# A change to a kernel

A Trainium2 kernel in raw Bass. Each change is traced through the code before it is run; then its result is given, and at the end why.

## The inputs

The reference program's inputs, by name, type and shape:

~~~text
x: float32 [16, 64, 256]
ctx_512: float32 [16, 64, 64]
L0_xattn_Wq: float32 [2048, 256]
L0_xattn_w_kc_q: float32 [16, 128, 192]
L0_xattn_w_kc_kv: float32 [16, 128, 64]
L0_xattn_W_qr: float32 [16, 192, 64]
L0_xattn_W_kr: float32 [16, 64, 64]
L0_xattn_Wo: float32 [256, 2048]
L0_ffn_router_w: float32 [16, 256]
L0_ffn_expert_bias: float32 [16]
L0_ffn_gate_proj: float32 [16, 256, 224]
L0_ffn_up_proj: float32 [16, 256, 224]
L0_ffn_down_proj: float32 [16, 224, 256]
~~~

## The kernel

This version passes the check below. Parts that the changes do not touch are left out, as marked.

~~~python
import math
from contextlib import ExitStack
import numpy as np
import concourse.bass as bass
from concourse import mybir
F32 = mybir.dt.float32
F16 = mybir.dt.float16
I32 = mybir.dt.int32
U32 = mybir.dt.uint32
ALU = mybir.AluOpType
ACT = mybir.ActivationFunctionType
AX = mybir.AxisListType
P = 128
B, S, D = 16, 64, 256
L, DC = 64, 64
H, K, CQ, R = 16, 128, 192, 64
E, F, TOPK = 16, 224, 4
T = B * S // P
IC = D // P
FH = F // 2
NP = H // 2
EPS = 1e-5
HALVES = (slice(0, 64), slice(64, 128))
XR = D + E + 1
CAP = B * S + P
ROWS = E * CAP
PH = 8
SEEN = 5
NT = (B * S * TOPK + PH * P - E) // P + E
UN = 8
NA = 4
BEHIND = 2
XB = 3
SURE = B * S * TOPK // P // UN
NG = -(-(NT + 1) // UN)
NOWHERE = 8192
C_IDN, C_ROPE_C, C_ROPE_S, C_HALF, C_IOTA, C_STEP, C_UPTO, C_G, C_GP, C_FLOOR, C_BASE, C_TRC, C_TRI, C_END = (
    int(v) for v in np.cumsum([0, P, DC, DC, 2, E, E * T, E * E, 1, 1, E, E, E, P]))
def build(nc, x, ctxd, const, wqrp, wkrb, kcqT_a, kcqp_b, wq, kckv, woT, rwT, bias, wgu, wd, out):
    with ExitStack() as es:
        def sb(name, shape, dt=F32):
            return es.enter_context(nc.sbuf_tensor(name, shape, dt))
        def sem(name):
            return es.enter_context(nc.semaphore(name))
        X = sb("X", [P, T, D])
        XNF = sb("XNF", [P, UN * XR])
        XN = XNF[:, 0:T * D].rearrange("p (t i) -> p t i", t=T)
        XNT = sb("XNT", [P, IC, T * P])
        KVD = sb("KVD", [P, B, DC])
        CN = sb("CN", [P, C_END])
        IDN = CN[:, C_IDN:C_IDN + P]
        RC = CN[:, C_ROPE_C:C_ROPE_C + DC]
        RS = CN[:, C_ROPE_S:C_ROPE_S + DC]
        HALF = CN[:, C_HALF:C_HALF + 2]
        IOTA = CN[:, C_IOTA:C_IOTA + E]
        STEP = CN[:, C_STEP:C_STEP + E * T].rearrange("p (e t) -> p e t", e=E)
        UPTO = CN[:, C_UPTO:C_UPTO + E * E].rearrange("p (e f) -> p e f", e=E)
        GCOL = CN[:, C_G:C_G + 1]
        GROW = CN[:, C_GP:C_GP + 1]
        FLOOR = CN[:, C_FLOOR:C_FLOOR + E]
        BASE = CN[:, C_BASE:C_BASE + E]
        TRC = CN[:, C_TRC:C_TRC + E]
        KR = sb("KR", [P, B, DC])
        KVT = sb("KVT", [P, B, L])
        QREG = sb("QREG", [P, H * CQ])
        WQR = QREG[:, NP * CQ:].rearrange("p (q c) -> p q c", q=NP)
        WKR = sb("WKR", [P, NP, P])
        WORK = sb("WORK", [P, 2 * H * K])
        KCA = WORK[:, 0:H * K].rearrange("p (h k) -> p h k", h=H)
        KCB = WORK[:, H * K:H * K + NP * K].rearrange("p (q k) -> p q k", q=NP)
        KT1 = WORK[:, H * K + NP * K:].rearrange("p (b d) -> p b d", d=DC)
        STAGE = sb("STAGE", [P, 2 * H * D])
        WQ = STAGE[:, 0:H * D].rearrange("p (h i) -> p h i", h=H)
        WO = STAGE[:, H * D:].rearrange("p (h i) -> p h i", h=H)
        WD = STAGE[0:FH, :].rearrange("p (e c i) -> p e c i", e=E, c=2)
        KCKV = sb("KCKV", [P, H, DC])
        CA = sb("CA", [P, H, DC])
        CB = sb("CB", [P, NP, 2, DC])
        EK = sb("EK", [P, H, DC])
        M = sb("M", [P, IC, H, DC])
        N = sb("N", [P, NP, D])
        GQ = QREG[:, 0:NP * P].rearrange("p (q n) -> p q n", q=NP)
        PR = WORK[:, 0:1024].rearrange("p (b q l) -> p b q l", b=2, q=NP)
        PT = WORK[:, 1024:2048].rearrange("p (b n) -> p b n", b=2)
        CT = WORK[:, 2048:3072].rearrange("p (q n) -> p q n", q=NP)
        NM = sb("NM", [P, 2, NP])
        SM = sb("SM", [P, 2, NP])
        RI = sb("RI", [P, 2, NP])
        ST6 = sb("ST6", [P, T, 6])
        MV = sb("MV", [P, T, 2])
        VE = sb("VE", [P, T])
        RSTD = sb("RSTD", [P, T])
# ... lines 93 to 96 left out
        MH = sb("MH", [P, 1])
        XE = sb("XE", [P, XB, XR])
        PADR = sb("PADR", [P, XR])
        XN2C = sb("XN2C", [P, IC, P])
        RW = sb("RW", [P, IC, E])
        BI = sb("BI", [P, E])
        LG = sb("LG", [P, E])
# ... lines 104 to 109 left out
        NAT = sb("NAT", [P, TOPK])
        S4 = sb("S4", [P, 1])
        R4 = sb("R4", [P, 1])
        OH = sb("OH", [P, TOPK, E])
        OW = sb("OW", [P, TOPK, E])
        OR = sb("OR", [P, TOPK, E])
        MT = sb("MT", [P, E], F16)
        TRI = sb("TRI", [P, P], F16)
        ONES = sb("ONES", [P, P], F16)
        RUN = sb("RUN", [P, E])
        RK = sb("RK", [P, E])
        PLACE = sb("PLACE", [P, XB, TOPK], I32)
        CMP = sb("CMP", [P, E, T])
        TE = sb("TE", [P, E])
        TR = sb("TR", [P, E])
        CUM = sb("CUM", [P, E, E])
        CS = sb("CS", [P, E])
        CI = sb("CI", [P, E])
        FL = sb("FL", [P, 3, E])
        EG = sb("EG", [P, 3])
        QE = sb("QE", [P, E])
        DQ = sb("DQ", [P, E])
        EXPG = sb("EXPG", [P, 1])
        NEXT = sb("NEXT", [P, 1])
        FROM = sb("FROM", [P, 1])
        BACK = sb("BACK", [P, P])
        MASK = sb("MASK", [P, P])
        DUMMY = sb("DUMMY", [P, 1])
        TAB = sb("TAB", [1, P], I32)
        TABR = sb("TABR", [1, P], I32)
        DIFF = sb("DIFF", [1, P])
        TABN = sb("TABN", [1, P], I32)
        IDX = sb("IDX", [P, UN], U32)
        XG = XNF[:, :].rearrange("p (u i) -> p u i", u=UN)
        XGT = XNT[:, 0, 0:2 * IC * P].rearrange("p (t c n) -> p t c n", t=2, c=IC)
        YW = WORK[:, 0:UN * D].rearrange("p (u i) -> p u i", u=UN)
        WC = sb("WC", [P, UN])
        ZERO = sb("ZERO", [P, D])
        WGU = sb("WGU", [P, E, IC, 2 * F])
        SG = WORK[:, 3072:3072 + 2 * F].rearrange("p (b f) -> p b f", b=2)
        AC = WORK[:, 3584:3584 + 2 * F].rearrange("p (b f) -> p b f", b=2)
        ACT_T = CA[0:FH, :, :].rearrange("p h d -> p (h d)")[:, 0:4 * P].rearrange("p (b c n) -> p b c n", b=2, c=2)
        bank = [es.enter_context(nc.psum_tensor(f"bank{i}", [P, 512], F32)) for i in range(8)]
        ld = {n: sem(f"ld_{n}") for n in ("x0", "x1", "kv", "const", "qr0", "qr1", "kc0", "kc1", "wq0", "wq1", "wq2", "wq3",
                                          "kckv", "wo0", "wo1", "router", "wgu", "wd")}
        setup = sem("setup")
        ln_stats, ln_aggr, ln_eps, ln_rstd, ln_done = (sem(n) for n in ("ln_stats", "ln_aggr", "ln_eps", "ln_rstd", "ln_done"))
        ropa, ropc = sem("rope_products"), sem("rope_done")
# ... lines 158 to 165 left out
        rcp_done, norm_done = sem("rcp_done"), sem("norm_done")
        pt_done, pt_evac = sem("pt_done"), sem("pt_evac")
        ctx_done, ctx_evac = sem("ctx_done"), sem("ctx_evac")
        out_done, x1_done = sem("out_done"), sem("x1_done")
        l2_stats, l2_aggr, l2_eps, l2_rstd, l2_done = (sem(n) for n in ("l2_stats", "l2_aggr", "l2_eps", "l2_rstd", "l2_done"))
        xt2_done, xt2_evac = sem("xt2_done"), sem("xt2_evac")
        rk_read, place_done, tok_done = sem("rk_read"), sem("place_done"), sem("tok_done")
        sent = [sem(f"sent{k}") for k in range(XB)]
        padded, mask_ready, floored = sem("padded"), sem("mask_ready"), sem("floored")
        warm, news_step, news_ready = sem("silu_table"), sem("news_step"), sem("news_ready")
        lg_done, lg_read, rt = sem("lg_done"), sem("lg_read"), sem("router_step")
        top_exp, xtra, wt_done = sem("top_exp"), sem("weights_step"), sem("weights_done")
        casts, mt_done, rk_done, rk = sem("casts"), sem("mt_done"), sem("rk_done"), sem("rank_step")
        tb, tab_done, tab_ready = sem("table_step"), sem("tab_done"), sem("tab_ready")
        x1_stored = sem("x1_stored")
        idx_ready, gathered = sem("idx_ready"), [sem(f"gathered{k}") for k in range(UN)]
        xg_done, xg_evac = sem("xg_done"), sem("xg_evac")
        scaled, added = sem("scaled"), [sem(f"added{k}") for k in range(NA)]
        gu_done, silu_done, act_done = sem("gu_done"), sem("silu_done"), sem("act_done")
        at_done, at_evac = sem("at_done"), sem("at_evac")
        y_done, wc_done = sem("y_done"), sem("wc_done")
        rows = nc.dram_tensor("rows", (ROWS + P, XR), F32, kind="Internal").ap()
        def nth_gather(q, j):
            return 16 * (q + j // UN + 1)
        def nth_add(q, j):
            return 16 * (UN // NA * q + j // NA + 1)
        def no_tile(t):
            return isinstance(t, int) and not 0 <= t < T
        def outside(g):
            return isinstance(g, int) and g < 0
        def first_rows(engine, g, n):
            _, e = nc.values_load_multi_w_load_instructions(
                TABR[0:1, bass.ds(g, n)], engines=(engine,), min_val=0, max_val=ROWS,
                skip_runtime_bounds_check_because="the table is made of minima with the number of rows")
            return list(e)
        def experts(engine, g, n, least=0, most=E - 1):
            _, e = nc.values_load_multi_w_load_instructions(
                TAB[0:1, bass.ds(g, n)], engines=(engine,), min_val=least, max_val=most,
                skip_runtime_bounds_check_because="the table is made of minima with E - 1 and of a count of tiles")
            return list(e)
        def tiles_used(engine):
            return experts(engine, P - 1, 1, B * S * TOPK // P, NT)[0]
        def positive(n):
            return not isinstance(n, int) or n > 0
        def news(engine, g, n):
            _, w = nc.values_load_multi_w_load_instructions(
                TABN[0:1, bass.ds(g, n)], engines=(engine,), min_val=0, max_val=16,
                skip_runtime_bounds_check_because="the table is made of comparisons, times 16")
            return [v & 16 for v in w]
        block = es.enter_context(nc.Block())
        @block.sync
        def _(sp):
            def part(dst, src, g, n):
                h = slice(n * g, n * g + n)
                return sp.dma_start(dst[:, h, :], src[:, h, :])
            for g in range(2):
                part(WQR, wqrp, g, 4).then_inc(ld[f"qr{g}"], 16)
            for g in range(2):
                part(KCA, kcqT_a, g, 8).then_inc(ld[f"kc{g}"], 16)
                part(KCB, kcqp_b, g, 4).then_inc(ld[f"kc{g}"], 16)
            for g in range(4):
                part(WQ, wq, g, 4).then_inc(ld[f"wq{g}"], 16)
            sp.dma_start(KCKV[:, :, :], kckv).then_inc(ld["kckv"], 16)
            for g in range(2):
                part(WO, woT, g, 8).then_inc(ld[f"wo{g}"], 16)
            sp.dma_start(RW[:, :, :], rwT).then_inc(ld["router"], 16)
            sp.dma_start(BI[:, :], bias).then_inc(ld["router"], 16)
            sp.wait_ge(setup, 5)
            sp.dma_start(rows[0:ROWS, :].rearrange("(e c) i -> c e i", c=CAP)[0:P, :, :],
                         PADR[:, :].unsqueeze(1).to_broadcast([P, E, XR])).then_inc(padded, 16)
            sp.dma_start(rows[ROWS:ROWS + P, :], PADR[:, :]).then_inc(padded, 16)
            sp.dma_start(WGU[:, :, :, :], wgu).then_inc(ld["wgu"], 16)
            sp.wait_ge(m_done, 4)
            sp.wait_ge(n_done, 4)
            sp.dma_start(WD, wd).then_inc(ld["wd"], 16)
            def store(t):
                sp.wait_ge(x1_done, t + 1)
                sp.dma_start(out[t * P:(t + 1) * P, :], X[:, t, :]).then_inc(x1_stored, 16)
            def scattered(n):
                for k in range(XB):
                    sp.wait_ge(sent[k], 16 * TOPK * len(range(k, n, XB)))
            def load(q, j, row):
                g = UN * q + j
                k = j % UN
                if positive(g - UN + 1):
                    sp.wait_ge(xg_done, g - UN + 1)
                    sp.wait_ge(wc_done, g - UN + 1)
                    sp.wait_ge(idx_ready, g - UN + 1)
                sp.dma_start(XG[:, k, :], rows[bass.ds(row, P), :]).then_inc(gathered[k], 16)
            def steps(q, ks):
                for k, row in zip(ks, first_rows(mybir.EngineType.SP, UN * q + ks[0] + 1, len(ks))):
                    load(q, k + 1, row)
# ... lines 258 to 262 left out
            store(T - 1)
            sp.wait_ge(tab_ready, 4)
            used = tiles_used(mybir.EngineType.SP)
            row = first_rows(mybir.EngineType.SP, PH, 1)[0]
            scattered(T)
            load(PH // UN, 0, row)
            with sp.Fori(PH // UN, SURE) as q:
                steps(q, range(UN))
            with sp.Fori(SURE, NG) as q:
                with sp.If(used > UN * q):
                    for k in range(UN):
                        with sp.If(used > UN * q + k):
                            steps(q, (k,))
            for n in range(UN * SURE, NT + 1):
                with sp.If(used == n):
                    for g in range(n - NA, n):
                        sp.wait_ge(added[g % NA], nth_add(0, g))
        @block.gpsimd
        def _(gp):
            gp.memset(ZERO[:, :], 0.0).then_inc(setup, 1)
            gp.memset(MH[:, :], -0.5).then_inc(setup, 1)
            gp.memset(CB[:, :, :, :], 0.0).then_inc(cb_zero, 1)
            gp.memset(NAT[:, :], math.e).then_inc(setup, 1)
            gp.memset(PADR[:, 0:D + E], 0.0).then_inc(setup, 1)
            gp.memset(PADR[:, D + E:XR], float(NOWHERE)).then_inc(setup, 1)
            gp.wait_ge(setup, 2)
            for u in range(2):
                gp.wait_ge(ln_eps, u + 1)
                h = slice(T // 2 * u, T // 2 * (u + 1))
                gp.tensor_tensor(RSTD[:, h], VE[:, h], MH[:, :].to_broadcast([P, T // 2]), ALU.pow).then_inc(ln_rstd, 1)
            gp.wait_ge(ld["kv"], 16)
            gp.wait_ge(ld["const"], 16)
            hd = DC // 2
            for lo in (0, hd):
                src = hd - lo
                gp.tensor_tensor(KT1[:, :, lo:lo + hd], KVD[:, :, src:src + hd],
                                 RS[:, lo:lo + hd].unsqueeze(1).to_broadcast([P, B, hd]), ALU.mult).then_inc(ropa, 1)
            gp.wait_ge(ropc, 1)
            def rstd2(t):
                if no_tile(t):
                    return
                gp.wait_ge(l2_eps, t + 1)
                gp.tensor_tensor(RSTD2[:, :], VE2[:, :], MH[:, :], ALU.pow).then_inc(l2_rstd, 1)
            def top(t):
                if no_tile(t):
                    return
                gp.wait_ge(setup, 5)
                gp.wait_ge(rt, 6 * t + 2)
                if positive(t):
                    gp.wait_ge(xtra, 4 * t)
                gp.tensor_tensor(X4[:, :], NAT[:, :], D4[:, :], ALU.pow).then_inc(top_exp, 1)
            def place(t, ks=range(TOPK)):
                if no_tile(t):
                    return
                if t == 0:
                    gp.wait_ge(padded, 32)
                gp.wait_ge(l2_done, t + 1)
                gp.wait_ge(wt_done, t + 1)
                gp.wait_ge(place_done, t + 1)
                for k in ks:
                    gp.indirect_dma_start(out=rows, out_offset=bass.IndirectOffsetOnAxis(ap=PLACE[:, t % XB, k:k + 1], axis=0),
                                          in_=XE[:, t % XB, :], in_offset=None).then_inc(sent[t % XB], 16)
            for i in range(1, T):
                top(i - 2)
                rstd2(i - 1)
                place(i - 2)
            top(T - 2)
            rstd2(T - 1)
            place(T - 2, range(0, TOPK // 2))
            top(T - 1)
            place(T - 2, range(TOPK // 2, TOPK))
            place(T - 1)
            gp.wait_ge(x1_stored, 16 * T)
            def met(*waits):
                waits = [(s, n if isinstance(n, int) else gp.to_reg(n)) for s, n in waits if positive(n)]
                gp.wait_ge(x1_stored, 16 * T)
                for s, n in waits:
                    gp.wait_ge(s, n)
            def add(q, k, new):
                g = UN * q + k
                met((scaled, g + 1), (idx_ready, g + 1), (added[k % NA], nth_add(q, k - NA)),
                    *((added[(k - i) % NA], nth_add(q, k - i) - 16 + new) for i in range(1, NA) if not outside(g - i)))
                gp.indirect_dma_start(out=out, out_offset=bass.IndirectOffsetOnAxis(ap=IDX[:, k:k + 1], axis=0),
                                      in_=YW[:, k, :], in_offset=None, bounds_check=B * S - 1, oob_is_err=False,
                                      compute_op=ALU.add).then_inc(added[k % NA], 16)
            for k in range(PH):
                add(0, k, 16)
            gp.wait_ge(tab_ready, 4)
            gp.wait_ge(news_ready, 1)
            used = tiles_used(mybir.EngineType.Pool)
            def steps(q, ks):
                for k, new in zip(ks, news(mybir.EngineType.Pool, UN * q + ks[0], len(ks))):
                    add(q, k, new)
            with gp.Fori(PH // UN, SURE) as q:
                steps(q, range(UN))
            with gp.Fori(SURE, NG) as q:
                with gp.If(used > UN * q):
                    for k in range(UN):
                        with gp.If(used > UN * q + k):
                            steps(q, (k,))
        @block.scalar
        def _(act):
            def evac(dst, src):
                return act.activation(dst, src, ACT.Copy)
            def part(dst, src, g, n):
                h = slice(n * g, n * g + n)
                return act.dma_start(dst[:, h, :], src[:, h, :])
            for g in range(2):
                part(WKR, wkrb, g, 4).then_inc(ld[f"qr{g}"], 16)
            for g in range(2):
                part(X, x, g, 4).then_inc(ld[f"x{g}"], 16)
            act.dma_start(CN[:, :], const).then_inc(ld["const"], 16)
            act.dma_start(KVD[:, :, :], ctxd).then_inc(ld["kv"], 16)
            def rotated(g):
                act.wait_ge(c_done, g + 1)
                evac(CA[:, 4 * g:4 * g + 4, :], bank[g][:, 0:256].rearrange("p (h d) -> p h d", h=4)).then_inc(c_evac, 1)
                act.wait_ge(cb_zero, 1)
                for u, lo in enumerate(HALVES):
                    evac(CB[lo, 2 * g:2 * g + 2, u, :],
                         bank[g][lo, 2 * P:2 * P + 2 * DC].rearrange("p (q d) -> p q d", q=2)).then_inc(c_evac, 1)
            def compressed(g):
                act.wait_ge(ek_done, g + 1)
                evac(EK[:, 4 * g:4 * g + 4, :],
                     bank[4 + g][:, 0:256].rearrange("p (h d) -> p h d", h=4)).then_inc(ek_evac, 1)
            def absorbed(g):
                act.wait_ge(m_done, g + 1)
                evac(M[:, :, 4 * g:4 * g + 4, :],
                     bank[g][:, :].rearrange("p (c h d) -> p c h d", c=IC, h=4)).then_inc(m_evac, 1)
            def inputs(g):
                act.wait_ge(xt_done, g + 1)
                evac(XNT[:, :, 2 * g * P:(2 * g + 2) * P],
                     bank[4 + g][:, :].rearrange("p (c n) -> p c n", c=IC)).then_inc(xt_evac, 1)
# ... lines 395 to 398 left out
            for g in range(4):
                absorbed(g)
                inputs(g)
            act.wait_ge(setup, 2)
            def queries(t, g):
                if no_tile(t):
                    return
                act.wait_ge(g_done, 2 * t + g + 1)
                if positive(t):
                    act.wait_ge(s_done, 2 * t)
                evac(GQ[:, 4 * g:4 * g + 4, :], bank[g][:, :].rearrange("p (q n) -> p q n", q=4)).then_inc(g_evac, 1)
            def exp(t, b):
                if no_tile(t):
                    return
                act.wait_ge(max_done, 2 * t + b + 1)
                if positive(t):
                    act.wait_ge(pt_done, 2 * t + b - 1)
                for q in range(NP):
                    to = q if b == 0 else q ^ 1
                    act.activation(PR[:, b, to, :], bank[2 + b][:, q * L:(q + 1) * L], ACT.Exp, bias=NM[:, b, q:q + 1],
                                   accum_out=SM[:, b, to:to + 1]).then_inc(exp_done, 1)
            def pt(t, b):
                if no_tile(t):
                    return
                act.wait_ge(pt_done, 2 * t + b + 1)
                if positive(t):
                    act.wait_ge(ctx_done, 2 * t)
                evac(PT[:, b, :], bank[2 + b][:, :]).then_inc(pt_evac, 1)
# ... lines 427 to 436 left out
            def xt2(t):
                if no_tile(t):
                    return
                act.wait_ge(xt2_done, t + 1)
                if positive(t):
                    act.wait_ge(lg_done, t)
                evac(XN2C[:, :, :], bank[7][:, 0:D].rearrange("p (c n) -> p c n", c=IC)).then_inc(xt2_evac, 1)
            def step(i):
# ... lines 445 to 448 left out
                if i == T - 1:
                    act.wait_ge(setup, 5)
                    act.activation(DUMMY[:, :], PADR[:, 0:1], ACT.Silu).then_inc(warm, 1)
                queries(i + 1, 0)
                pt(i, 1)
# ... lines 454 to 459 left out
            for i in range(T):
                step(i)
            def index(q, j):
                g = UN * q + j
                if outside(g):
                    return
                act.wait_ge(gathered[j % UN], nth_gather(q, j))
                n = nth_add(q, j - UN)
                if positive(n):
                    act.wait_ge(added[j % NA], n)
                if isinstance(g, int) and g < PH:
                    act.activation(IDX[:, j % UN:j % UN + 1], XG[:, j % UN, D + E:XR], ACT.Copy).then_inc(idx_ready, 1)
                    return
                act.activation(IDX[:, j % UN:j % UN + 1], MASK[:, bass.ds(g, 1)], ACT.Identity,
                               bias=XG[:, j % UN, D + E:XR]).then_inc(idx_ready, 1)
            def rows_t(q, j):
                g = UN * q + j
                if outside(g):
                    return
                act.wait_ge(xg_done, g + 1)
                if positive(g - 1):
                    act.wait_ge(gu_done, g - 1)
                evac(XGT[:, j % 2, :, :], bank[0][:, 0:IC * P].rearrange("p (c n) -> p c n", c=IC)).then_inc(xg_evac, 1)
            def silu(q, j):
                g = UN * q + j
                if outside(g):
                    return
                act.wait_ge(gu_done, g + 1)
                if positive(g - 1):
                    act.wait_ge(act_done, g - 1)
                act.activation(SG[:, j % 2, :], bank[2 + j % 2][:, 0:F], ACT.Silu).then_inc(silu_done, 1)
            def act_t(q, j):
                g = UN * q + j
                if outside(g):
                    return
                act.wait_ge(at_done, g + 1)
                if positive(g - 1):
                    act.wait_ge(y_done, g - 1)
                evac(ACT_T[:, j % 2, :, :], bank[1][0:FH, 0:2 * P].rearrange("p (c n) -> p c n", c=2)).then_inc(at_evac, 1)
            def steps(q, ks):
                for k in ks:
                    rows_t(q, k + 1)
                    index(q, k + 1)
                    silu(q, k)
                    act_t(q, k - 1)
            def tail(q, k):
                act_t(q, k - 1)
# ... lines 507 to 513 left out
            for k in range(1, PH - 1):
                steps(0, (k,))
            act.wait_ge(tab_ready, 4)
            act.wait_ge(mask_ready, 1)
            steps(0, (PH - 1,))
            used = tiles_used(mybir.EngineType.Activation)
            with act.Fori(PH // UN, SURE) as q:
                steps(q, range(UN))
            with act.Fori(SURE, NG) as q:
                with act.If(used >= UN * q):
                    for k in range(UN):
                        with act.If(used > UN * q + k):
                            steps(q, (k,))
                        with act.If(used == UN * q + k):
                            tail(q, k)
        @block.vector
        def _(dve):
            def output_weights(j):
                dve.wait_ge(n_done, j + 1)
                dve.tensor_copy(N[:, 2 * j:2 * j + 2, :],
                                bank[(6, 7, 4, 5)[j]][:, :].rearrange("p (h o) -> p h o", h=2)).then_inc(n_evac, 1)
            for u in range(2):
                half = range(T // 2 * u, T // 2 * (u + 1))
                dve.wait_ge(ld[f"x{u}"], 16)
                for t in half:
# ... lines 539 to 543 left out
                dve.tensor_scalar(VE[:, half.start:half.stop], MV[:, half.start:half.stop, 1], EPS, None,
                                  ALU.add).then_inc(ln_eps, 1)
            def normalize(u):
                dve.wait_ge(ln_rstd, u + 1)
                for t in range(T // 2 * u, T // 2 * (u + 1)):
                    dve.tensor_scalar(XN[:, t, :], X[:, t, :], MV[:, t, 0:1], RSTD[:, t:t + 1],
                                      ALU.subtract, ALU.mult).then_inc(ln_done, 1)
            normalize(0)
            dve.wait_ge(ld["kv"], 16)
            dve.wait_ge(ld["const"], 16)
            dve.tensor_tensor(KR[:, :, :], KVD[:, :, :], RC[:, :].unsqueeze(1).to_broadcast([P, B, DC]),
                              ALU.mult).then_inc(ropa, 1)
            dve.wait_ge(ropa, 3)
            dve.tensor_tensor(KR[:, :, :], KR[:, :, :], KT1[:, :, :], ALU.add).then_inc(ropc, 1)
            normalize(1)
            dve.wait_ge(kvt_done, 1)
            for v in range(2):
                dve.tensor_copy(KVT[:, :, :].rearrange("p (c v) l -> p v c l", v=2)[:, v, :, :],
                                bank[4 + v][:, :].rearrange("p (c l) -> p c l", c=B // 2)).then_inc(kvt_evac, 1)
            dve.wait_ge(setup, 2)
            def maximum(t, b):
                if no_tile(t):
                    return
                dve.wait_ge(s_done, 2 * t + b + 1)
                dve.tensor_reduce(NM[:, b, :], bank[2 + b][:, :].rearrange("p (q l) -> p q l", q=NP), AX.X, ALU.max,
                                  negate=True).then_inc(max_done, 1)
            def norm(t, b):
                if no_tile(t):
                    return
                u = 2 * t + b
                dve.wait_ge(exp_done, NP * (u + 1))
                dve.reciprocal(RI[:, b, :], SM[:, b, :]).then_inc(rcp_done, 1)
                dve.wait_ge(rcp_done, u + 1)
                dve.tensor_tensor(PR[:, b, :, :], PR[:, b, :, :], RI[:, b, :].unsqueeze(2).to_broadcast([P, NP, L]),
                                  ALU.mult).then_inc(norm_done, 1)
            def wait_alone(s, n):
                dve.wait_ge(setup, 2)
                dve.wait_ge(s, n)
            def residual(t):
# ... lines 583 to 626 left out
            def weights_scale(t):
                r = 6 * t
                dve.wait_ge(top_exp, t + 1)
                dve.tensor_reduce(S4[:, :], X4[:, :], AX.X, ALU.add).then_inc(xtra, 1)
                dve.wait_ge(xtra, 4 * t + 1)
                dve.reciprocal(R4[:, :], S4[:, :]).then_inc(rt, 1)
                dve.wait_ge(rt, r + 6)
                dve.tensor_scalar(W4[:, :], X4[:, :], R4[:, :], None, ALU.mult).then_inc(xtra, 1)
            def weights_place(t):
                dve.wait_ge(xtra, 4 * t + 2)
                dve.tensor_tensor(OW[:, :, :], OH[:, :, :], W4[:, :].unsqueeze(2).to_broadcast([P, TOPK, E]),
                                  ALU.mult).then_inc(xtra, 1)
            def weights_sum(t):
                dve.wait_ge(xtra, 4 * t + 3)
                dve.tensor_reduce(XE[:, t % XB, D:D + E], OW[:, :, :].rearrange("p k e -> p e k"), AX.X, ALU.add).then_inc(wt_done, 1)
                dve.sem_inc(xtra, 1)
            def weights(t):
                if no_tile(t):
                    return
                weights_scale(t)
                weights_place(t)
                weights_sum(t)
            def tally(t):
# ... lines 650 to 657 left out
                dve.wait_ge(rk, 2 * t + 1)
                dve.tensor_tensor(RUN[:, :], bank[6][:, D + P + E:D + P + 2 * E], RUN[:, :], ALU.add).then_inc(rk_read, 1)
                dve.tensor_tensor(OR[:, :, :], OH[:, :, :], RK[:, :].unsqueeze(1).to_broadcast([P, TOPK, E]),
                                  ALU.mult).then_inc(rk, 1)
                dve.wait_ge(rk, 2 * t + 2)
                if t >= XB:
                    dve.wait_ge(sent[t % XB], 16 * TOPK * (t // XB))
                with nc.allow_low_precision(reason="a sum of one whole number and of zeros is exact"):
                    dve.tensor_reduce(PLACE[:, t % XB, :], OR[:, :, :], AX.X, ALU.add).then_inc(place_done, 1)
                if t == SEEN - 1:
                    dve.wait_ge(rk_read, t + 1)
                    dve.tensor_tensor(RUN[:, :], RUN[:, :], FLOOR, ALU.max).then_inc(floored, 1)
            def step(i, first=False):
                maximum(i, 0)
                maximum(i, 1)
# ... lines 673 to 686 left out
            for k in range(XB):
                dve.tensor_scalar(XE[:, k, D + E:XR], GCOL, float(k * P), None, ALU.add).then_inc(casts, 1)
            dve.wait_ge(casts, 4 + XB)
            for i in range(T):
                step(i, first=(i == 0))
            def weight(q, j, e):
                g = UN * q + j
                if outside(g):
                    return
                dve.wait_ge(gathered[j % UN], nth_gather(q, j))
                if positive(g - UN + 1):
                    dve.wait_ge(scaled, g - UN + 1)
                dve.tensor_copy(WC[:, j % UN:j % UN + 1], XG[:, j % UN, bass.ds(D + e, 1)]).then_inc(wc_done, 1)
            def product(q, j):
                g = UN * q + j
                if outside(g):
                    return
                dve.wait_ge(silu_done, g + 1)
                if positive(g - 1):
                    dve.wait_ge(at_done, g - 1)
                dve.tensor_tensor(AC[:, j % 2, :], SG[:, j % 2, :], bank[2 + j % 2][:, F:2 * F], ALU.mult).then_inc(act_done, 1)
            def weigh(q, j):
                g = UN * q + j
                if outside(g):
                    return
                dve.wait_ge(y_done, g + 1)
                dve.wait_ge(wc_done, g + 1)
                if positive(nth_add(q, j - UN)):
                    dve.wait_ge(added[j % NA], nth_add(q, j - UN))
                dve.tensor_scalar(YW[:, j % UN, :], bank[4 + j % 2][:, 0:D], WC[:, j % UN:j % UN + 1], None,
                                  ALU.mult).then_inc(scaled, 1)
            def steps(q, ks):
                e = experts(mybir.EngineType.DVE, UN * q + ks[0] + 1, len(ks))
                for k in ks:
                    weight(q, k + 1, e[k - ks[0]])
                    product(q, k)
                    weigh(q, k - BEHIND)
            def tail(q, k):
                weigh(q, k - 2)
                weigh(q, k - 1)
            def tiles_of_experts():
                dve.wait_ge(rk_read, T)
                dve.tensor_tensor(CMP[:, :, :], RUN[:, :].unsqueeze(2).to_broadcast([P, E, T]), STEP, ALU.is_gt).then_inc(tb, 1)
                dve.wait_ge(tb, 1)
                dve.tensor_reduce(TE[:, :], CMP[:, :, :], AX.X, ALU.add).then_inc(tb, 1)
                dve.wait_ge(tb, 2)
                dve.tensor_tensor(CUM[:, :, :], TE[:, :].unsqueeze(1).to_broadcast([P, E, E]), UPTO, ALU.mult).then_inc(tb, 1)
                dve.scalar_tensor_tensor(TR[:, :], TE[:, :], -float(P), TRC, ALU.mult, ALU.add).then_inc(tb, 1)
                dve.scalar_tensor_tensor(QE[:, :], RUN[:, :], -float(P), STEP[:, :, 0], ALU.add, ALU.max).then_inc(tb, 1)
                dve.wait_ge(tb, 5)
                dve.tensor_reduce(CS[:, :], CUM[:, :, :], AX.X, ALU.add).then_inc(tb, 1)
                dve.tensor_tensor(DQ[:, 0:E - 1], QE[:, 1:E], QE[:, 0:E - 1], ALU.subtract).then_inc(tb, 1)
                dve.wait_ge(tb, 6)
                dve.tensor_tensor(CI[:, :], CS[:, :], BASE, ALU.add).then_inc(tb, 1)
            def first_rows_of_tiles():
                dve.wait_ge(tb, 8)
                dve.scalar_tensor_tensor(FL[:, 1, :], CI[:, :], GCOL, TR[:, :], ALU.is_le, ALU.mult).then_inc(tb, 1)
                dve.scalar_tensor_tensor(FL[:, 2, :], CI[:, :], GCOL, DQ[:, :], ALU.is_le, ALU.mult).then_inc(tb, 1)
                dve.tensor_scalar(FL[:, 0, :], CI[:, :], GCOL, None, ALU.is_le).then_inc(tb, 1)
                dve.tensor_copy(TAB[:, P - 1:P], CI[0:1, E - 1:E]).then_inc(tab_ready, 1)
                dve.tensor_copy(TAB[:, 0:PH], IOTA[0:1, 0:PH]).then_inc(tab_ready, 1)
                dve.wait_ge(tb, 11)
                dve.tensor_reduce(EG[:, :], FL[:, :, :], AX.X, ALU.add).then_inc(tb, 1)
                dve.wait_ge(tb, 12)
                dve.tensor_scalar(NEXT[:, :], EG[:, 1:2], GROW, float(ROWS), ALU.add, ALU.min).then_inc(tb, 1)
                dve.tensor_scalar(EXPG[:, :], EG[:, 0:1], float(E - 1), None, ALU.min).then_inc(tb, 1)
                dve.wait_ge(tb, 13)
                dve.scalar_tensor_tensor(FROM[:, :], EG[:, 2:3], QE[:, 0:1], NEXT[:, :], ALU.add, ALU.min).then_inc(tb, 1)
                dve.wait_ge(tb, 15)
                dve.tensor_tensor(BACK[:, :], NEXT[:, :].to_broadcast([P, P]), FROM[:, :].to_broadcast([P, P]),
                                  ALU.subtract).then_inc(tb, 1)
            def tables():
                dve.wait_ge(tab_done, 1)
                dve.tensor_copy(TABR[:, :], bank[7][0:1, P:2 * P]).then_inc(tab_ready, 1)
                dve.tensor_copy(TAB[:, PH:P - 1], bank[7][0:1, PH:P - 1]).then_inc(tab_ready, 1)
                dve.wait_ge(tab_ready, 4)
                dve.tensor_tensor(DIFF[:, 1:P - 1], TAB[:, 1:P - 1], TAB[:, 0:P - 2], ALU.not_equal).then_inc(news_step, 1)
                dve.wait_ge(news_step, 1)
                dve.tensor_scalar(TABN[:, 1:P - 1], DIFF[:, 1:P - 1], 16.0, None, ALU.mult).then_inc(news_ready, 1)
                dve.wait_ge(tab_done, 2)
                dve.tensor_scalar(MASK[:, :], bank[6][:, 0:P], GCOL, float(NOWHERE), ALU.is_gt, ALU.mult).then_inc(mask_ready, 1)
            for k in range(3):
                weight(0, k, k)
            router(T - 2)
            weights(T - 2)
            residual(T - 1)
            norm2(T - 1)
            tally(T - 2)
# ... lines 775 to 801 left out
            with dve.Fori(PH // UN, SURE) as q:
                steps(q, range(UN))
            with dve.Fori(SURE, NG) as q:
                with dve.If(used >= UN * q):
                    for k in range(UN):
                        with dve.If(used > UN * q + k):
                            steps(q, (k,))
                        with dve.If(used == UN * q + k):
                            tail(q, k)
        @block.tensor
        def _(pe):
            def rotated(g):
                pe.wait_ge(ld[f"qr{g // 2}"], 32)
                for q in range(2 * g, 2 * g + 2):
                    o = (q % 2) * P
                    for u in HALVES:
                        pe.matmul(bank[g][u, o:o + P], WQR[:, q, u], WKR[:, q, :], start=True, stop=True)
                    o = 2 * P + (q % 2) * DC
                    for u in HALVES:
                        last = pe.matmul(bank[g][u, o:o + DC], WQR[:, q, P:CQ], WKR[:, q, u], start=True, stop=True)
                last.then_inc(c_done, 1)
            def compressed(g):
                pe.wait_ge(ld[f"kc{g // 2}"], 32)
                pe.wait_ge(c_evac, 3 * g + 3)
                for q in range(2 * g, 2 * g + 2):
                    o = (q % 2) * P
                    for v in range(2):
# ... lines 829 to 831 left out
                        for u in HALVES:
                            last = pe.matmul(bank[4 + g][u, to], KCA[:, 2 * q + v, u], CA[:, 2 * q + v, :],
                                             start=False, stop=True)
                last.then_inc(ek_done, 1)
            def absorbed(g):
                pe.wait_ge(ld[f"wq{g}"], 16)
                pe.wait_ge(ek_evac, g + 1)
                for h in range(4 * g, 4 * g + 4):
                    for c in range(IC):
                        o = (4 * c + h % 4) * DC
                        for u in HALVES:
                            last = pe.matmul(bank[g][u, o:o + DC], WQ[:, h, c * P + u.start:c * P + u.stop], EK[:, h, :],
                                             start=True, stop=True)
                last.then_inc(m_done, 1)
            def inputs(g):
                pe.wait_ge(ld["const"], 16)
                pe.wait_ge(ek_evac, g + 1)
                pe.wait_ge(ln_done, 2 * g + 2)
                for t in (2 * g, 2 * g + 1):
                    for c in range(IC):
                        o = c * 2 * P + (t % 2) * P
                        last = pe.transpose(bank[4 + g][:, o:o + P], XN[:, t, c * P:(c + 1) * P], IDN)
                last.then_inc(xt_done, 1)
            def contexts():
                pe.wait_ge(ropc, 1)
                pe.wait_ge(xt_evac, 2)
                for b in range(B):
                    rows = HALVES[b % 2]
                    for u in HALVES:
                        last = pe.matmul(bank[4 + b % 2][u, (b // 2) * L:(b // 2 + 1) * L], KR[rows, b, :], IDN[rows, rows],
                                         start=True, stop=True)
                last.then_inc(kvt_done, 1)
            def output_weights(j):
                pe.wait_ge(ld["kckv"], 16)
                pe.wait_ge(ld[f"wo{j // 2}"], 16)
                pe.wait_ge(xt_evac, 4)
                pe.wait_ge(kvt_evac, 2)
                for h2 in range(2):
                    for p2 in range(2):
                        h = 4 * j + 2 * p2 + h2
                        last = pe.matmul(bank[(6, 7, 4, 5)[j]][64 * p2:64 * p2 + 64, h2 * D:(h2 + 1) * D], KCKV[:, h, :],
                                         WO[:, h, :], start=True, stop=True)
                last.then_inc(n_done, 1)
# ... lines 875 to 912 left out
            def transposed(t, b):
                if no_tile(t):
                    return
                pe.wait_ge(norm_done, 2 * t + b + 1)
                for j in range(4):
                    last = pe.transpose(bank[2 + b][:, j * P:(j + 1) * P],
                                        PR[:, b, 2 * j:2 * j + 2, :].rearrange("p q l -> p (q l)"), IDN)
                last.then_inc(pt_done, 1)
# ... lines 921 to 945 left out
            def route(t):
                if no_tile(t):
                    return
                pe.wait_ge(l2_done, t + 1)
                if positive(t):
                    pe.wait_ge(lg_read, t)
                for c in range(IC):
                    last = pe.transpose(bank[7][:, c * P:(c + 1) * P], XE[:, t % XB, c * P:(c + 1) * P], IDN)
                last.then_inc(xt2_done, 1)
            def logits(t):
                if no_tile(t):
                    return
                pe.wait_ge(xt2_evac, t + 1)
                if not positive(t):
                    pe.wait_ge(ld["router"], 32)
                for c in range(IC):
                    last = pe.matmul(bank[7][:, D:D + E], XN2C[:, c, :], RW[:, c, :], start=(c == 0), stop=(c == IC - 1))
                last.then_inc(lg_done, 1)
            def ranks(t):
                if no_tile(t):
                    return
                pe.wait_ge(mt_done, t + 1)
                if positive(t):
                    pe.wait_ge(rk_read, t)
                pe.matmul(bank[6][:, D + P:D + P + E], TRI[:, :], MT[:, :], start=True, stop=True)
                pe.matmul(bank[6][:, D + P + E:D + P + 2 * E], ONES[:, :], MT[:, :], start=True, stop=True).then_inc(rk_done, 1)
# ... lines 972 to 1003 left out
            def tables():
                pe.wait_ge(lg_read, T)
                pe.wait_ge(rk_read, T)
                pe.wait_ge(tb, 15)
                pe.matmul(bank[7][0:1, 0:P], EXPG[:, :], IDN, start=True, stop=True)
                pe.matmul(bank[7][0:1, P:2 * P], FROM[:, :], IDN, start=True, stop=True).then_inc(tab_done, 1)
                pe.wait_ge(tb, 16)
                pe.matmul(bank[6][:, 0:P], BACK[:, :], IDN, start=True, stop=True).then_inc(tab_done, 1)
# ... lines 1012 to 1057 left out
            def steps(q, ks):
                e = experts(mybir.EngineType.PE, UN * q + ks[0] - BEHIND, len(ks) + BEHIND)
                for k in ks:
                    turn(q, k + 1)
                    gate_up(q, k, e[k - ks[0] + BEHIND])
                    turn_act(q, k - 1)
                    down(q, k - BEHIND, e[k - ks[0]])
            def tail(q, k):
                e = experts(mybir.EngineType.PE, UN * q + k - BEHIND, BEHIND)
                turn_act(q, k - 1)
                down(q, k - 2, e[0])
                down(q, k - 1, e[1])
            def fore(k):
                turn(0, k + 1)
                gate_up(0, k, k)
            def aft(k):
                turn_act(0, k - 1)
                down(0, k - BEHIND, k - BEHIND)
# ... lines 1076 to 1114 left out
_OUT = ((B, S, D), "float32")
def kernel(**inputs):
# ... lines 1117 to 1119 left out
    def w(name):
        return a["L0_xattn_" + name]
    def f(name):
        return a["L0_ffn_" + name]
# ... lines 1124 to 1133 left out
    const = np.concatenate([np.eye(P, dtype=np.float32), np.concatenate([cos, cos]), np.concatenate([sin, sin]),
                            np.repeat(np.eye(2, dtype=np.float32), P // 2, axis=0),
                            np.tile(np.arange(E, dtype=np.float32), (P, 1)),
                            np.tile((np.arange(E)[:, None] * CAP + np.arange(T) * P).astype(np.float32).reshape(1, E * T), (P, 1)),
                            np.tile(upto.reshape(1, E * E), (P, 1)),
                            np.arange(P, dtype=np.float32).reshape(P, 1), P * (np.arange(P, dtype=np.float32) - (PH - 1)).reshape(P, 1), np.tile(phase, (P, 1)), ahead], axis=1)
# ... lines 1140 to 1161 left out
    args = [nc.dram_tensor(k, v.shape, mybir.dt.from_np(v.dtype), kind="ExternalInput").ap() for k, v in arrays.items()]
    res = nc.dram_tensor("out", (B * S, D), F32, kind="ExternalOutput").ap()
# ... lines 1164 to 1167 left out
~~~

## The check

Each version is built for the chip and then run in the instruction-level simulator with its race detector on. The run must end, and the outputs must be finite and agree with the reference within bounds. A version can fail by a data race, a semaphore race, a deadlock, NaN or inf, wrong values, a read of memory that it has not written, or a refusal by the build. The simulator fills memory that was never written with NaN and refuses most reads of bytes that still belong to an earlier tile.

## Change 1, to the kernel above

~~~diff
--- before.py
+++ after.py
@@ -28,10 +28,10 @@
 SEEN = 5
 NT = (B * S * TOPK + PH * P - E) // P + E
 UN = 8
-NA = 4
 BEHIND = 2
 XB = 3
 SURE = B * S * TOPK // P // UN
+CH = 4
 NG = -(-(NT + 1) // UN)
 NOWHERE = 8192
 C_IDN, C_ROPE_C, C_ROPE_S, C_HALF, C_IOTA, C_STEP, C_UPTO, C_G, C_GP, C_FLOOR, C_BASE, C_TRC, C_TRI, C_END = (
@@ -137,14 +137,14 @@
         DUMMY = sb("DUMMY", [P, 1])
         TAB = sb("TAB", [1, P], I32)
         TABR = sb("TABR", [1, P], I32)
-        DIFF = sb("DIFF", [1, P])
-        TABN = sb("TABN", [1, P], I32)
         IDX = sb("IDX", [P, UN], U32)
         XG = XNF[:, :].rearrange("p (u i) -> p u i", u=UN)
         XGT = XNT[:, 0, 0:2 * IC * P].rearrange("p (t c n) -> p t c n", t=2, c=IC)
         YW = WORK[:, 0:UN * D].rearrange("p (u i) -> p u i", u=UN)
         WC = sb("WC", [P, UN])
         ZERO = sb("ZERO", [P, D])
+        SUMA = M[:, :, :, :].rearrange("p c h d -> p (c h d)").rearrange("p (c i) -> p c i", c=CH)
+        SUMB = N[:, :, :].rearrange("p q i -> p (q i)").rearrange("p (c i) -> p c i", c=CH)
         WGU = sb("WGU", [P, E, IC, 2 * F])
         SG = WORK[:, 3072:3072 + 2 * F].rearrange("p (b f) -> p b f", b=2)
         AC = WORK[:, 3584:3584 + 2 * F].rearrange("p (b f) -> p b f", b=2)
@@ -172,23 +172,25 @@
         rk_read, place_done, tok_done = sem("rk_read"), sem("place_done"), sem("tok_done")
         sent = [sem(f"sent{k}") for k in range(XB)]
         padded, mask_ready, floored = sem("padded"), sem("mask_ready"), sem("floored")
-        warm, news_step, news_ready = sem("silu_table"), sem("news_step"), sem("news_ready")
+        part_in = [[sem(f"part{a}{c}") for c in range(CH)] for a in range(2)]
+        summed, warm = sem("summed"), sem("silu_table")
         lg_done, lg_read, rt = sem("lg_done"), sem("lg_read"), sem("router_step")
         top_exp, xtra, wt_done = sem("top_exp"), sem("weights_step"), sem("weights_done")
         casts, mt_done, rk_done, rk = sem("casts"), sem("mt_done"), sem("rk_done"), sem("rank_step")
         tb, tab_done, tab_ready = sem("table_step"), sem("tab_done"), sem("tab_ready")
-        x1_stored = sem("x1_stored")
+        x1_stored, zeroed = sem("x1_stored"), sem("zeroed")
         idx_ready, gathered = sem("idx_ready"), [sem(f"gathered{k}") for k in range(UN)]
         xg_done, xg_evac = sem("xg_done"), sem("xg_evac")
-        scaled, added = sem("scaled"), [sem(f"added{k}") for k in range(NA)]
+        scaled, added, merged = sem("scaled"), [sem("added_even"), sem("added_odd")], sem("merged")
         gu_done, silu_done, act_done = sem("gu_done"), sem("silu_done"), sem("act_done")
         at_done, at_evac = sem("at_done"), sem("at_evac")
         y_done, wc_done = sem("y_done"), sem("wc_done")
         rows = nc.dram_tensor("rows", (ROWS + P, XR), F32, kind="Internal").ap()
+        odd = nc.dram_tensor("odd", (B * S, D), F32, kind="Internal").ap()
         def nth_gather(q, j):
             return 16 * (q + j // UN + 1)
         def nth_add(q, j):
-            return 16 * (UN // NA * q + j // NA + 1)
+            return 16 * (UN // 2 * q + j // 2 + 1)
         def no_tile(t):
             return isinstance(t, int) and not 0 <= t < T
         def outside(g):
@@ -207,11 +209,8 @@
             return experts(engine, P - 1, 1, B * S * TOPK // P, NT)[0]
         def positive(n):
             return not isinstance(n, int) or n > 0
-        def news(engine, g, n):
-            _, w = nc.values_load_multi_w_load_instructions(
-                TABN[0:1, bass.ds(g, n)], engines=(engine,), min_val=0, max_val=16,
-                skip_runtime_bounds_check_because="the table is made of comparisons, times 16")
-            return [v & 16 for v in w]
+        def chunk(acc, c):
+            return acc.rearrange("(p t) i -> p (t i)", p=P).rearrange("p (c i) -> p c i", c=CH)[:, c, :]
         block = es.enter_context(nc.Block())
         @block.sync
         def _(sp):
@@ -238,6 +237,8 @@
             sp.wait_ge(m_done, 4)
             sp.wait_ge(n_done, 4)
             sp.dma_start(WD, wd).then_inc(ld["wd"], 16)
+            sp.wait_ge(setup, 2)
+            sp.dma_start(odd.rearrange("(t p) i -> p t i", p=P), ZERO[:, :].unsqueeze(1).to_broadcast([P, T, D])).then_inc(zeroed, 16)
             def store(t):
                 sp.wait_ge(x1_done, t + 1)
                 sp.dma_start(out[t * P:(t + 1) * P, :], X[:, t, :]).then_inc(x1_stored, 16)
@@ -273,10 +274,18 @@
                     for k in range(UN):
                         with sp.If(used > UN * q + k):
                             steps(q, (k,))
-            for n in range(UN * SURE, NT + 1):
-                with sp.If(used == n):
-                    for g in range(n - NA, n):
-                        sp.wait_ge(added[g % NA], nth_add(0, g))
+            def closed(a):
+                for n in range(UN * SURE, NT + 1):
+                    with sp.If(used == n):
+                        last = n - 1 - (n - 1 - a) % 2
+                        sp.wait_ge(added[a], nth_add(0, last))
+            closed(1)
+            for c in range(CH):
+                sp.dma_start(SUMB[:, c, :], chunk(odd, c)).then_inc(part_in[1][c], 16)
+            for c in range(0, CH, 2):
+                sp.wait_ge(summed, c + 1)
+                sp.dma_start(chunk(out, c), SUMA[:, c, :]).then_inc(merged, 16)
+            sp.wait_ge(merged, 16 * CH)
         @block.gpsimd
         def _(gp):
             gp.memset(ZERO[:, :], 0.0).then_inc(setup, 1)
@@ -333,33 +342,33 @@
             place(T - 2, range(TOPK // 2, TOPK))
             place(T - 1)
             gp.wait_ge(x1_stored, 16 * T)
+            gp.wait_ge(zeroed, 16)
             def met(*waits):
                 waits = [(s, n if isinstance(n, int) else gp.to_reg(n)) for s, n in waits if positive(n)]
-                gp.wait_ge(x1_stored, 16 * T)
+                gp.wait_ge(zeroed, 16)
                 for s, n in waits:
                     gp.wait_ge(s, n)
-            def add(q, k, new):
-                g = UN * q + k
-                met((scaled, g + 1), (idx_ready, g + 1), (added[k % NA], nth_add(q, k - NA)),
-                    *((added[(k - i) % NA], nth_add(q, k - i) - 16 + new) for i in range(1, NA) if not outside(g - i)))
-                gp.indirect_dma_start(out=out, out_offset=bass.IndirectOffsetOnAxis(ap=IDX[:, k:k + 1], axis=0),
-                                      in_=YW[:, k, :], in_offset=None, bounds_check=B * S - 1, oob_is_err=False,
-                                      compute_op=ALU.add).then_inc(added[k % NA], 16)
+            def add(q, j):
+                g = UN * q + j
+                if outside(g):
+                    return
+                met((scaled, g + 1), (idx_ready, g + 1), (added[j % 2], nth_add(q, j - 2)))
+                gp.indirect_dma_start(out=out if j % 2 == 0 else odd,
+                                      out_offset=bass.IndirectOffsetOnAxis(ap=IDX[:, j % UN:j % UN + 1], axis=0),
+                                      in_=YW[:, j % UN, :], in_offset=None, bounds_check=B * S - 1, oob_is_err=False,
+                                      compute_op=ALU.add).then_inc(added[j % 2], 16)
             for k in range(PH):
-                add(0, k, 16)
+                add(0, k)
             gp.wait_ge(tab_ready, 4)
-            gp.wait_ge(news_ready, 1)
             used = tiles_used(mybir.EngineType.Pool)
-            def steps(q, ks):
-                for k, new in zip(ks, news(mybir.EngineType.Pool, UN * q + ks[0], len(ks))):
-                    add(q, k, new)
             with gp.Fori(PH // UN, SURE) as q:
-                steps(q, range(UN))
+                for k in range(UN):
+                    add(q, k)
             with gp.Fori(SURE, NG) as q:
                 with gp.If(used > UN * q):
                     for k in range(UN):
                         with gp.If(used > UN * q + k):
-                            steps(q, (k,))
+                            add(q, k)
         @block.scalar
         def _(act):
             def evac(dst, src):
@@ -466,7 +475,7 @@
                 act.wait_ge(gathered[j % UN], nth_gather(q, j))
                 n = nth_add(q, j - UN)
                 if positive(n):
-                    act.wait_ge(added[j % NA], n)
+                    act.wait_ge(added[j % 2], n)
                 if isinstance(g, int) and g < PH:
                     act.activation(IDX[:, j % UN:j % UN + 1], XG[:, j % UN, D + E:XR], ACT.Copy).then_inc(idx_ready, 1)
                     return
@@ -526,6 +535,14 @@
                             steps(q, (k,))
                         with act.If(used == UN * q + k):
                             tail(q, k)
+            for n in range(UN * SURE, NT + 1):
+                with act.If(used == n):
+                    act.wait_ge(added[0], nth_add(0, n - 1 - (n - 1) % 2))
+            for c in range(CH):
+                act.dma_start(SUMA[:, c, :], chunk(out, c)).then_inc(part_in[0][c], 16)
+            for c in range(1, CH, 2):
+                act.wait_ge(summed, c + 1)
+                act.dma_start(chunk(out, c), SUMA[:, c, :]).then_inc(merged, 16)
         @block.vector
         def _(dve):
             def output_weights(j):
@@ -712,7 +729,7 @@
                 dve.wait_ge(y_done, g + 1)
                 dve.wait_ge(wc_done, g + 1)
                 if positive(nth_add(q, j - UN)):
-                    dve.wait_ge(added[j % NA], nth_add(q, j - UN))
+                    dve.wait_ge(added[j % 2], nth_add(q, j - UN))
                 dve.tensor_scalar(YW[:, j % UN, :], bank[4 + j % 2][:, 0:D], WC[:, j % UN:j % UN + 1], None,
                                   ALU.mult).then_inc(scaled, 1)
             def steps(q, ks):
@@ -759,10 +776,6 @@
                 dve.wait_ge(tab_done, 1)
                 dve.tensor_copy(TABR[:, :], bank[7][0:1, P:2 * P]).then_inc(tab_ready, 1)
                 dve.tensor_copy(TAB[:, PH:P - 1], bank[7][0:1, PH:P - 1]).then_inc(tab_ready, 1)
-                dve.wait_ge(tab_ready, 4)
-                dve.tensor_tensor(DIFF[:, 1:P - 1], TAB[:, 1:P - 1], TAB[:, 0:P - 2], ALU.not_equal).then_inc(news_step, 1)
-                dve.wait_ge(news_step, 1)
-                dve.tensor_scalar(TABN[:, 1:P - 1], DIFF[:, 1:P - 1], 16.0, None, ALU.mult).then_inc(news_ready, 1)
                 dve.wait_ge(tab_done, 2)
                 dve.tensor_scalar(MASK[:, :], bank[6][:, 0:P], GCOL, float(NOWHERE), ALU.is_gt, ALU.mult).then_inc(mask_ready, 1)
             for k in range(3):
@@ -808,6 +821,10 @@
                             steps(q, (k,))
                         with dve.If(used == UN * q + k):
                             tail(q, k)
+            for c in range(CH):
+                for a in range(2):
+                    dve.wait_ge(part_in[a][c], 16)
+                dve.tensor_tensor(SUMA[:, c, :], SUMA[:, c, :], SUMB[:, c, :], ALU.add).then_inc(summed, 1)
         @block.tensor
         def _(pe):
             def rotated(g):
~~~

### Trace

1. Hunks in order.
- Constants: `NA` goes, `CH = 4` comes.
- Buffers: `DIFF` and `TABN` go. `SUMA` views `M` and `SUMB` views `N`, each as [128, 4, 512].
- Semaphores: `news_step`, `news_ready` and four `added` go. Eight `part_in`, `summed`, `zeroed`, `merged` and two `added` come. A DRAM tensor `odd` (1024, 256) comes. `nth_add` divides by 2.
- `news` goes and `chunk` comes.
- SP: a DMA zeroes `odd`; the closing loop becomes `closed(1)`, loads of `SUMB`, stores of chunks 0 and 2, and a wait on `merged`.
- Pool: `met` waits `zeroed`; `add` alternates `out` and `odd`.
- ACT: the index in `added`, then a closing wait, loads of `SUMA`, stores of chunks 1 and 3.
- DVE: the index in `added`, the news lines removed, and a final sum of four chunks.

2. Constants first. T = 8, NT = (4096 + 1024 - 16)//128 + 16 = 39 + 16 = 55. SURE = 4, NG = 7. The closing loops run n from 32 to 55, and `used` is declared between 32 and NT.

3. View sizes. `M` is [128, 2, 16, 64], 2048 fp32 per partition, so 4 × 512 fits. `N` is [128, 8, 256], also 2048. Both take the fp32 default of `sb`. `chunk` turns (1024, 256) into 128 × (8·256 = 2048) and then 4 × 512. Every DMA here therefore pairs [128, 512] with [128, 512].

4. Does `odd` get written before it is added to? `sp.dma_start(odd.rearrange("(t p) i -> p t i", p=P), ...)` names 8 × 128 = 1024 rows of 256, which is the whole tensor, each element once. Its source `ZERO` is written by the first Pool memset. SP has already passed `sp.wait_ge(setup, 5)`, which covers all five setup memsets, so the new `setup` wait of 2 adds nothing. Pool holds at `gp.wait_ge(zeroed, 16)` before any add. The first accumulate therefore finds zeros.

5. Could removing `x1_stored` from `met` let an add into `out` pass the X stores? The line `gp.wait_ge(x1_stored, 16 * T)` still stands before `met` is defined, and Pool executes it once ahead of the first add. The value 128 is the full total of eight stores, so a partial count cannot meet it. Closed there.

6. Accumulates on the same bytes. The Trainium skill's DMA page says an accumulate beside another access to the same bytes loses a write, and that the completion semaphore must be waited on.
- Add 0 goes to `out`, with `nth_add(0, -2)` = 16·(-1 + 1) = 0, skipped. Add 1 goes to `odd`, also 0.
- Add 2 waits `added[0]` >= 16·(0 + 1) = 16, which is add 0 complete. Add 3 waits `added[1]` >= 16.
- Middle: q = 2, k = 0 (tile 16) waits 16·(8 - 1 + 1) = 128, which is even tiles 0..14, eight of them. k = 5 (tile 21) waits 16·(8 + 1 + 1) = 160, ten odd tiles 1..19.
- Tile 54 (q = 6, k = 6): 16·(24 + 2 + 1) = 432, even tiles 0..52, 27 of them.

Each tensor thus has at most one add in flight. Adds of opposite parity touch different tensors, so the removed `news` waits have no remaining pair to order.

7. Can a wait on `added` be met by the wrong increments? The same skill page warns about two DMAs in flight sharing one semaphore. Here the next add on a semaphore is issued only after the former reached its full count, so every value 16·m means exactly the first m adds of that parity.

8. Slot reuse. `index` and `weigh` wait `added[j % 2]` at `nth_add(q, j - UN)`. Tile 8 in `index` arrives as q = 0, j = 8: 16·(0 + 1) = 16, tile 0 complete. Tile 9 as q = 1, j = 1: 16·(4 + (-7)//2 + 1) = 16·(4 - 4 + 1) = 16 on `added[1]`, tile 1 complete. The `IDX` and `YW` slots are free when rewritten. Does this wait starve an add? Of the counts that grow with the tiles, tile g-8's add depends only on `scaled`, `idx_ready` and an older add, so there is no cycle.

9. Closing waits. Odd: n = 32 gives last = 31 - 0 = 31 and 256, the 16 odd tiles. n = 33 gives 32 - 1 = 31, again 256. n = 55 gives 54 - 1 = 53 and 16·27 = 432. Even on ACT: n = 32 gives 31 - 1 = 30 and 256; n = 55 gives 54 and 16·28 = 448, the 28 even tiles. All finish before the loads.

10. Do the loads into `SUMA` and `SUMB` overwrite weights still being read? Pool's last add waited `scaled`, DVE's `weigh` waited `y_done`, and PE raises that in `down`, after the projection matmuls in PE order. The PSUM page says matmuls start and complete in program order. `project`, `query` and `down` are partly left out, so the exact readers of `M` and `N` are not visible, but attention for tile 7 feeds `x1_done` and so `x1_stored`, which Pool passed before its adds. That chain also orders the readers before either load.

11. The final sum. Each `part_in[a][c]` belongs to one DMA and is waited at 16. DVE then adds chunk c in place; both inputs are fp32 in SBUF from partition 0, so the two-quadrant hazard is absent. `summed` reaches c + 1 in DVE order. SP waits 1 and 3, ACT waits 2 and 4: each covers its chunk.

12. Does a store to `out` collide with a load of `out`? Chunk c is flat p·2048 + c·512 to +511, disjoint from the other chunks. Store c follows `part_in[0][c]` through `summed`. The load of chunk 3 may still run while chunk 0 is stored, on different bytes. Runs are 2048 bytes, above the 512-byte read-modify-write limit.

13. Ending. `merged` gets four DMAs from two queues and only the total 64 is waited. SP's two stores come before that wait, and ACT's depend on `summed` alone; no cycle.

14. What went with the removed DVE lines? `dve.wait_ge(tab_ready, 4)` also ordered DVE's writes of `TAB` before its own register loads in `experts`. Pool and ACT print their own wait of 4. DVE's lines between `tables` and its `Fori`, 775 to 801, are left out, so whether another such wait stands there cannot be settled. ACT and Pool place it right before `tiles_used`, and printed code shows no DVE load without it.

15. Resources: seven more semaphores net, while SBUF shrinks by `DIFF` and `TABN`. The indirect target `odd` has the shape of `out`, so `bounds_check=B * S - 1` still discards `NOWHERE` rows.

16. Weighing: no printed line yields a fault. The riskiest new access is the load of `SUMA` from `out` over old `M`, closed by ACT's wait on `added[0]` at the last even tile. The residual doubt is the removed DVE wait of step 14. The forecast is a pass.

Verdict before the run: it passes the check (chance of passing: 85 in 100).

### Result

The version failed with a data race.

~~~text
RaceCondition: Single-core race (core 0)
READ(TAB) without proper synchronization with prior op WRITE(TAB) which is DVE instruction #300, but this READ is only synchronized with DVE instructions through #297.
Prior Instruction I-2853 : DVE TensorCopy out=[dt.int32@TAB_set+8:[[128, 1], [1, 119]]] in=[dt.float32@bank7_set+8:[[512, 1], [1, 119]]]  update:S[tab_ready]++1
Current Instruction I-2868 : DVE TensorLoad out=[R[DVE_tmp_load_TAB_2867]] in=[dt.int32@TAB_set+8:[[128, 1], [1, 1]]] 
~~~

## Trying a fix

Step 14 names the fault: the removed `dve.wait_ge(tab_ready, 4)`. Write #300 is the copy into `TAB[:, PH:P - 1]`, 119 elements from 8; the register load reads element 8, synchronized only through #297. Restoring that wait in `tables`, before any later DVE load, covers all four `tab_ready` increments.

~~~diff
--- before.py
+++ after.py
@@ -777,4 +777,5 @@
                 dve.tensor_copy(TABR[:, :], bank[7][0:1, P:2 * P]).then_inc(tab_ready, 1)
                 dve.tensor_copy(TAB[:, PH:P - 1], bank[7][0:1, PH:P - 1]).then_inc(tab_ready, 1)
+                dve.wait_ge(tab_ready, 4)
                 dve.wait_ge(tab_done, 2)
                 dve.tensor_scalar(MASK[:, :], bank[6][:, 0:P], GCOL, float(NOWHERE), ALU.is_gt, ALU.mult).then_inc(mask_ready, 1)
~~~

All four increments of `tab_ready` come from earlier DVE copies, so the wait cannot deadlock, and it orders every `TAB` write before the later register loads. No buffer or semaphore is added. The remaining risk is a second fault that the early stop hid, in the accumulates into `odd` or in the loads over `M` and `N`, whose readers are partly left out. Their printed counts hold, so a pass is likely. Chance of passing: 86 in 100.

The patched version passed the check.

The run confirms that the fault is closed and that no second one showed behind it in the simulator; the patched version was not run on a chip. The call of `tables` and the load of element 8 stand in lines left out, so that the wait precedes that load rests on the run and not on printed code. It is a cure and keeps all of the change but the removal of this wait. It gives up one overlap: `MASK` needs nothing from `TAB`, yet now waits for the copies. The wait could also stand after the `MASK` line, still inside `tables`; no run tried that.

## Why change 1 failed

The deciding rule, from the Trainium skill's VectorE page, is that program order on one engine does not make a read after a write safe. Before the change the deleted wait both guarded the `DIFF` comparison and held DVE until its own copies had completed. The remaining `tab_done` wait hangs on matmuls that need no copy.

On a chip (not run), a stale load would give a wrong expert number and so a wrong weight column. The page's measured cases are other instructions, so harm from this load is possible rather than shown.

The trace in hindsight. Step 14 saw what the removed wait had ordered, then wrote "printed code shows no DVE load without it", and step 16 forecast a pass.

That sentence is false. The printed `with dve.Fori(PH // UN, SURE) as q: steps(q, range(UN))` loads `TAB` through `experts`, and after the deletion no printed DVE line waits on `tab_ready`. The load in the message is an earlier one, in lines left out: it reads element 8 alone, while the first load in that loop begins at element 9. The waits in ACT and Pool order DVE only once DVE waits, directly or through a chain of waits, on something that those engines raise after them, and the message shows that no such wait had ordered the flagged load. Step 14 is also loose in saying that ACT places its wait right before `tiles_used`: the `mask_ready` wait and `steps(0, (PH - 1,))` stand between. Step 14 rightly left open whether lines 775 to 801 hold a second DVE wait; the message shows that none ordered the load of element 8.

Tracing `tab_done` 2 back through `tb` 16 to `BACK` would have shown that the wait left in place does not prove the copy complete.

Step 16 then weighed the doubt below the `SUMA` load, which the message does not concern and which raised nothing in the patched version's run. The recounted numbers in steps 2, 6, 8, 9 and 15 hold.

To carry over. When a deleted block contains a semaphore wait, list every later access on that engine that relied on it, including register loads of a table the same engine wrote, and trace whether any remaining wait reaches the last write. Another engine's wait on the same semaphore counts only if the reading engine, before its read, waits, directly or through a chain of waits, on something that the other engine raises after that wait.
